# A change to a kernel

A Trainium2 kernel in raw Bass. Each change is traced through the code before it is run; then its result is given, and at the end why.

## The reference

~~~python
import numpy as np
import jax
import jax.numpy as jnp
def _softmax(x, axis=-1):
    return jax.nn.softmax(x, axis=axis)
def _gelu(x):
    return jax.nn.gelu(x, approximate=True)
def _silu(x):
    return jax.nn.silu(x)
def _sigmoid(x):
    return jax.nn.sigmoid(x)
def _layernorm(x, axis=-1, eps=1e-05):
    m = jnp.mean(x, axis=axis, keepdims=True)
    v = jnp.var(x, axis=axis, keepdims=True)
    return (x - m) / jnp.sqrt(v + eps)
def _scatter_add(tgt, idx, src, axis=0):
    return tgt.at[idx].add(src)
def _segment_sum(src, seg, n):
    return jax.ops.segment_sum(src, seg, n)
kernel_name = 'mk_rec_standalone_d1_rec_r8_c248be'
def setup_inputs(seed: int=0):
    np.random.seed(seed)
    _w = jnp.asarray
    def _rec_inputs():
        import jax
        import jax.numpy as jnp
        _rk = jax.random.key(seed)
        r_feature = -0.0002422 + 0.999987 * jax.random.normal(jax.random.fold_in(_rk, 1), (512, 200, 64), jnp.float32)
        return r_feature
    r_feature = _rec_inputs()
    def _L0_rec_setup():
        import jax, jax.numpy as jnp
        import numpy as np
        B, F, E = (256, 200, 64)
        key = jax.random.key(seed)
        k1, k2 = jax.random.split(key)
        feature = jax.random.normal(k1, (B, F, E), dtype=jnp.float32)
        weight = 0.01 * jax.random.normal(k2, (F, E, E), dtype=jnp.float32)
        return {'feature': feature, 'weight': weight}
    _L0_rec_all = _L0_rec_setup()
    _L0_rec_in = {k: v for k, v in _L0_rec_all.items() if k in ('weight',)}
    del _L0_rec_all
    return {'r_feature': r_feature, 'L0_rec_weight': _L0_rec_in['weight']}
def reference(r_feature, L0_rec_weight):
    import jax
    import jax.numpy as jnp
    def _L0_rec_ref(feature, weight):
        import jax, jax.numpy as jnp
        import numpy as np
        B, F, E = (256, 200, 64)
        bilinear = jnp.einsum('bie,ied->bid', feature, weight)
        out = jnp.einsum('bid,bjd->bij', bilinear, feature)
        return out
    y = _L0_rec_ref(r_feature, L0_rec_weight)
    return y
_drawn_inputs = setup_inputs
def setup_inputs(seed=0):
    import zlib
    import numpy as np
    out = dict(_drawn_inputs(seed))
    spreads = {}
    factors = {}
    for name, (base, spread) in spreads.items():
        noise = np.random.default_rng([zlib.crc32(name.encode()), seed]).standard_normal(out[name].shape)
        drawn = base * np.exp(spread * noise) if base else spread * noise
        out[name] = jnp.asarray(drawn.astype(out[name].dtype))
    for name, factor in factors.items():
        out[name] = (out[name] * factor).astype(out[name].dtype)
    return out
~~~

## The kernel

This version passes the check below.

~~~python
import concourse.bass as bass
from concourse import mybir
F32 = mybir.dt.float32
BATCH, FIELDS, EMB = 512, 200, 64
GROUPS = 4
HALVES = 2
QUADS = BATCH // GROUPS // 4
HALF_SAMPLES = 2 * QUADS
CHUNK, CHUNKS = 64, 3
TAIL, TAIL_FIRST, TAIL_TILE = 8, 192, 32
PART = FIELDS // 2
PIECES = 8
PIECE_QUADS = QUADS // PIECES
PART0_LOADS = 8
BANK = 512
BANK_PAIRS = 4
BANK_FIELDS = BANK // HALF_SAMPLES
MIX_FIELDS = 2 * BANK_FIELDS
MIX_UNITS = CHUNK // MIX_FIELDS
TILES = QUADS // 4
MIX_AFTER = (1, 3, 5, 6)
TAIL_MIX_AFTER = 6
LAST_WAITED = MIX_AFTER[(PART - CHUNK) // MIX_FIELDS]
TAIL_AFTER = (2, 4)
SLOTS = 6
STRIPS = 2
STRIP_STORES = STRIPS * 16
W_OWN = FIELDS // 2
OWN_FIELDS = MIX_FIELDS // 2
W_CUTS = [OWN_FIELDS * n for n in range(MIX_UNITS)] + [CHUNK // 2, CHUNK, W_OWN]
def own_index(field):
    unit, r = divmod(field, MIX_FIELDS)
    own = min(MIX_FIELDS, FIELDS - unit * MIX_FIELDS) // 2
    return r // own, unit * OWN_FIELDS + r % own
def half_rows(h):
    return slice(h * EMB, (h + 1) * EMB)
def next_chunk(g, c):
    return (g, c + 1) if c + 1 < CHUNKS else (g + 1, 0)
def walk(score, tail, mix, tail_mix):
    n = 0
    for m in range(MIX_UNITS):
        mix(n, 0, 0, m)
        n += 1
    for g in range(GROUPS):
        for c in range(CHUNKS):
            for t in range(TILES):
                for u in range(2):
                    score(n, g, c, t, u)
                    n += 1
                if c == 1 and t in TAIL_AFTER:
                    tail(n, g, TAIL_AFTER.index(t))
                    n += 1
                to, chunk = next_chunk(g, c)
                if t in MIX_AFTER and to < GROUPS:
                    mix(n, to, chunk, MIX_AFTER.index(t))
                    n += 1
                if c == 0 and t == TAIL_MIX_AFTER:
                    tail_mix(n, g)
                    n += 1
def count_copies():
    copies, readers, number, tiles = [], [], {}, []
    def add(n, act, dve, banks, *key):
        a, d = copies[-1] if copies else (0, 0)
        copies.append((a + act, d + dve))
        readers.append(banks)
        number[key] = n
    def score(n, g, c, t, u):
        add(n, u == 0, u == 1, ((u,), (u,)), "score", g, c, t, u)
        if u == 1:
            tiles.append(("score", g, c, t))
    def tail(n, g, e):
        add(n, e == 0, e == 1, ((e,), (e,)), "tail", g, e)
        if e == 1:
            tiles.append(("tail", g))
    def mix(n, g, c, m):
        add(n, 1 if m % 2 == 0 else 2, 2 if m % 2 == 0 else 1, ((m % 2,), (1 - m % 2,)), "mix", g, c, m)
    def tail_mix(n, g):
        add(n, 1, 1, ((0, 1), ()), "tail_mix", g)
    walk(score, tail, mix, tail_mix)
    return copies, readers, number, tiles
COPIES, READERS, NUMBER, OUT_TILES = count_copies()
TILE_OF = {tile: k for k, tile in enumerate(OUT_TILES)}
def build(nc, x, weight, out, out_tail):
    sb = lambda name, shape: nc.alloc_sbuf_tensor(name, shape, F32)
    w_sb = sb("w_sb", [128, 2, W_OWN, EMB])
    x_sb = sb("x_sb", [128, 3, QUADS, PART, 2])
    mixed = sb("mixed", [128, 2, QUADS, CHUNK, 2])
    tails = sb("tails", [128, QUADS, 2 * TAIL_TILE // (2 * TAIL), HALVES, TAIL])
    tile = sb("tile", [128, SLOTS, 2, HALVES, 2 * FIELDS])
    psum = nc.alloc_psum_tensor("psum", [128, 2 * BANK_PAIRS, BANK], F32)
    sem = nc.alloc_semaphore
    zeroed = sem("zeroed")
    w_loaded = [sem(f"w_loaded{n}") for n in range(len(W_CUTS) - 1)]
    w_crossed = [sem("w_crossed_act"), sem("w_crossed_dve"), sem("w_crossed_pool")]
    part0_loaded = [sem(f"part0_loaded{b}") for b in range(2)]
    part1_loaded = [sem(f"part1_loaded{p}") for p in range(PIECES)]
    unit_ready = sem("unit_ready")
    copied = [sem("copied_act"), sem("copied_dve")]
    slot_out = [sem(f"slot_out{s}") for s in range(SLOTS)]
    def load_part0(eng, g, n):
        size = QUADS // PART0_LOADS
        quads = slice(n * size, (n + 1) * size)
        eng.dma_start(x_sb[:, 2 * (g % 2), quads], x[g, 0, :, quads]).then_inc(part0_loaded[g % 2], 16)
    def load_part1(eng, g, p):
        quads = slice(p * PIECE_QUADS, (p + 1) * PIECE_QUADS)
        eng.dma_start(x_sb[:, 1, quads], x[g, 1, :, quads]).then_inc(part1_loaded[p], 16)
    with nc.Block() as block:
        @block.sync
        def _(sp):
            def load_w(n):
                own = slice(W_CUTS[n], W_CUTS[n + 1])
                sp.dma_start(w_sb[:, 0, own, :], weight[:, own, :]).then_inc(w_loaded[n], 16)
            for n in range(PART0_LOADS):
                load_part0(sp, 0, n)
            for n in range(MIX_UNITS):
                load_w(n)
            for p in range(PIECES):
                load_part1(sp, 0, p)
            for n in range(MIX_UNITS, len(W_CUTS) - 1):
                load_w(n)
            for k, (kind, g, *rest) in enumerate(OUT_TILES):
                to = out_tail[g] if kind == "tail" else out[g, rest[0], rest[1]]
                for e in range(2):
                    n = NUMBER[("tail", g, e) if kind == "tail" else ("score", g, *rest, e)]
                    sp.wait_ge(copied[e], COPIES[n][e])
                for i in range(STRIPS):
                    sp.dma_start(to[i::STRIPS], tile[i::STRIPS, k % SLOTS]).then_inc(slot_out[k % SLOTS], 16)
                if kind == "score" and g + 1 < GROUPS:
                    c, t = rest
                    if c == 0:
                        load_part0(sp, g + 1, t)
                    if c == CHUNKS - 1:
                        load_part1(sp, g + 1, t)
            for s in range(SLOTS):
                sp.wait_ge(slot_out[s], STRIP_STORES * len(range(s, len(OUT_TILES), SLOTS)))
        @block.gpsimd
        def _(pool):
            nc.gpsimd.memset(tails[:], 0.0).then_inc(zeroed, 1)
            done = 0
            units = list(range(MIX_UNITS, CHUNKS * MIX_UNITS))
            for unit in units[:MIX_UNITS] + [CHUNKS * MIX_UNITS] + units[MIX_UNITS:]:
                own = slice(unit * OWN_FIELDS, min((unit + 1) * OWN_FIELDS, W_OWN))
                pool.wait_ge(w_loaded[MIX_UNITS if unit < 2 * MIX_UNITS else MIX_UNITS + 1], 16)
                for h in range(HALVES):
                    if done:
                        pool.wait_ge(w_crossed[2], done)
                    nc.gpsimd.tensor_copy(w_sb[half_rows(h), 1, own, :], w_sb[half_rows(1 - h), 0, own, :]).then_inc(
                        w_crossed[2], 1)
                    done += 1
        @block.tensor
        def _(pe):
            def wait_bank(n, b):
                old = n - BANK_PAIRS
                if old >= 0:
                    for e in READERS[old][b]:
                        if b == 0 or e not in READERS[old][0]:
                            pe.wait_ge(copied[e], COPIES[old][e])
            def wait_copies(n):
                for e in range(2):
                    pe.wait_ge(copied[e], COPIES[n][e])
            def wait_part0(g):
                pe.wait_ge(part0_loaded[g % 2], 16 * PART0_LOADS * (g // 2 + 1))
            def wait_part1(g, p):
                pe.wait_ge(part1_loaded[p], 16 * (g + 1))
            def w_field(h, field):
                own, place = own_index(field)
                return w_sb[half_rows(h), 0 if own == h else 1, place, :]
            def x_field(g, h, field):
                part = 1 if field >= PART else 2 * (g % 2)
                return x_sb[half_rows(h), part, :, field % PART, :]
            def x_sample(g, h, quad, pair):
                return x_sb[half_rows(h), g % 2:g % 2 + 2, quad, :, pair]
            def mix(n, g, c, m):
                first = c * CHUNK + m * MIX_FIELDS
                if c == 0 and m == 0:
                    wait_part0(g)
                if g == 0 and c == 0:
                    pe.wait_ge(w_loaded[m], 16)
                    for e in range(2):
                        pe.wait_ge(w_crossed[e], m + 1)
                elif g == 0:
                    pe.wait_ge(w_crossed[2], 2 * ((c - 1) * MIX_UNITS + m + 1 + (c > 1)))
                if first <= PART < first + MIX_FIELDS:
                    for p in range(MIX_AFTER[m] + 1, PIECES):
                        wait_part1(g, p)
                bank = n % BANK_PAIRS * 2
                for r in range(BANK_FIELDS):
                    for swap in range(2):
                        field = first + swap * BANK_FIELDS + r
                        if r == 0:
                            wait_bank(n, swap)
                        for h in range(HALVES):
                            last = nc.tensor.matmul(
                                psum[half_rows(h ^ swap), bank + swap, r * HALF_SAMPLES:(r + 1) * HALF_SAMPLES],
                                w_field(h, field), x_field(g, h, field), start=True, stop=True)
                last.then_inc(unit_ready, 1)
            def tail_mix(n, g):
                wait_bank(n, 0)
                if g == 0:
                    pe.wait_ge(w_crossed[2], 2 * (MIX_UNITS + 1))
                for r in range(TAIL):
                    for h in range(HALVES):
                        last = nc.tensor.matmul(
                            psum[half_rows(h), n % BANK_PAIRS * 2, r * HALF_SAMPLES:(r + 1) * HALF_SAMPLES],
                            w_field(h, TAIL_FIRST + r), x_field(g, h, TAIL_FIRST + r),
                            start=True, stop=True)
                last.then_inc(unit_ready, 1)
            def score(n, g, c, t, u):
                if t == 0 and u == 0:
                    wait_copies(NUMBER["mix", g, c, MIX_UNITS - 1])
                if c == 0 and u == 0 and t <= LAST_WAITED:
                    wait_part1(g, t)
                for a in range(2):
                    quad = 4 * t + 2 * u + a
                    for pair in range(2):
                        for h in range(HALVES):
                            if a == 0 and pair == 0:
                                wait_bank(n, h)
                            last = nc.tensor.matmul(
                                psum[half_rows(pair), n % BANK_PAIRS * 2 + h, a * FIELDS:(a + 1) * FIELDS],
                                mixed[half_rows(h), (CHUNKS * g + c) % 2, quad, :, pair],
                                x_sample(g, h, quad, pair), start=True, stop=True)
                last.then_inc(unit_ready, 1)
            def tail(n, g, e):
                if e == 0:
                    pe.wait_ge(zeroed, 1)
                    wait_copies(NUMBER["tail_mix", g])
                for half_unit in range(2):
                    wait_bank(n, half_unit)
                    for piece in range(2):
                        for pair in range(2):
                            for column in range(4):
                                quad = 16 * e + 8 * half_unit + 4 * piece + column
                                weights = tails[:, quad].rearrange("p b h r -> p (b h r)")
                                last = nc.tensor.matmul(
                                    psum[column * TAIL_TILE:(column + 1) * TAIL_TILE,
                                         n % BANK_PAIRS * 2 + half_unit, piece * FIELDS:(piece + 1) * FIELDS],
                                    weights[:, pair * TAIL_TILE:(pair + 1) * TAIL_TILE],
                                    x_sb[:, g % 2:g % 2 + 2, quad, :, pair], start=pair == 0, stop=pair == 1)
                last.then_inc(unit_ready, 1)
            walk(score, tail, mix, tail_mix)
        def copies(eng, copy, engine):
            def copy_tile(n, k):
                if k >= SLOTS:
                    eng.wait_ge(slot_out[k % SLOTS], STRIP_STORES * (k // SLOTS))
                bank = n % BANK_PAIRS * 2
                copy(tile[:, k % SLOTS, engine], psum[:, bank:bank + 2, 0:2 * FIELDS]).then_inc(copied[engine], 1)
            def score(n, g, c, t, u):
                if u == engine:
                    eng.wait_ge(unit_ready, n + 1)
                    copy_tile(n, TILE_OF["score", g, c, t])
            def tail(n, g, e):
                if e == engine:
                    eng.wait_ge(unit_ready, n + 1)
                    copy_tile(n, TILE_OF["tail", g])
            def mix(n, g, c, m):
                eng.wait_ge(unit_ready, n + 1)
                swap = (m + engine) % 2
                source = psum[:, n % BANK_PAIRS * 2 + swap, :].rearrange(
                    "p (r q s) -> p q r s", r=BANK_FIELDS, q=QUADS)
                first = m * MIX_FIELDS + swap * BANK_FIELDS
                to = mixed[:, (CHUNKS * g + c) % 2, :, first:first + BANK_FIELDS, :]
                if swap:
                    for h in range(HALVES):
                        copy(to[half_rows(h)], source[half_rows(1 - h)]).then_inc(copied[engine], 1)
                else:
                    copy(to, source).then_inc(copied[engine], 1)
            def tail_mix(n, g):
                eng.wait_ge(unit_ready, n + 1)
                eng.wait_ge(zeroed, 1)
                source = psum[half_rows(engine), n % BANK_PAIRS * 2, :].rearrange(
                    "p (r q b) -> p q b r", r=TAIL, q=QUADS)
                copy(tails[half_rows(engine), :, 0:4:3, engine, :], source).then_inc(copied[engine], 1)
            for n in range(MIX_UNITS):
                own = slice(n * OWN_FIELDS, (n + 1) * OWN_FIELDS)
                eng.wait_ge(w_loaded[n], 16)
                copy(w_sb[half_rows(engine), 1, own, :], w_sb[half_rows(1 - engine), 0, own, :]).then_inc(
                    w_crossed[engine], 1)
            walk(score, tail, mix, tail_mix)
        @block.scalar
        def _(act):
            copies(act, nc.scalar.copy, 0)
        @block.vector
        def _(dve):
            copies(dve, nc.vector.tensor_copy, 1)
def kernel(r_feature, L0_rec_weight):
    import numpy as np
    import concourse.bacc as bacc
    from concourse.bass_utils import run_bass_kernel_spmd
    x = np.asarray(r_feature).reshape(GROUPS, HALVES, QUADS, 2, 2, PART, EMB)
    x = np.ascontiguousarray(x.transpose(0, 4, 1, 6, 2, 5, 3)).reshape(GROUPS, 2, HALVES * EMB, QUADS, PART, 2)
    w = np.empty((HALVES, EMB, W_OWN, EMB), np.float32)
    for field in range(FIELDS):
        own, place = own_index(field)
        w[own, :, place] = np.asarray(L0_rec_weight)[field]
    w = w.reshape(HALVES * EMB, W_OWN, EMB)
    nc = bacc.Bacc("TRN2", target_bir_lowering=False, num_devices=1)
    args = [nc.dram_tensor("x_dram", x.shape, F32, kind="ExternalInput").ap(),
            nc.dram_tensor("w_dram", w.shape, F32, kind="ExternalInput").ap()]
    shapes = {"out_dram": (GROUPS, CHUNKS, TILES, 128, 2, HALVES, 2 * FIELDS),
              "out_tail_dram": (GROUPS, 128, 2, HALVES, 2 * FIELDS)}
    args += [nc.dram_tensor(n, s, F32, kind="ExternalOutput").ap() for n, s in shapes.items()]
    build(nc, *args)
    r = run_bass_kernel_spmd(nc, [{"x_dram": x, "w_dram": w}], core_ids=[0]).results[0]
    rows = r["out_dram"].reshape(GROUPS, CHUNKS, TILES, 2, CHUNK, 2, HALVES, 2, FIELDS)
    rows = rows.transpose(0, 6, 2, 5, 7, 3, 1, 4, 8).reshape(GROUPS, HALVES, HALF_SAMPLES, TAIL_FIRST, FIELDS)
    tail = r["out_tail_dram"].reshape(GROUPS, 4, 2, HALVES, TAIL, 2, 2, 2, FIELDS)
    tail = tail.transpose(0, 3, 5, 6, 7, 1, 2, 4, 8).reshape(GROUPS, HALVES, HALF_SAMPLES, TAIL, FIELDS)
    whole = np.concatenate([rows, tail], axis=3)
    whole[1::2] = np.concatenate([whole[1::2, ..., PART:], whole[1::2, ..., :PART]], axis=-1)
    return whole.reshape(BATCH, FIELDS, FIELDS)
~~~

## The check

Each version is built for the chip and then run in the instruction-level simulator with its race detector on. The run must end, and the outputs must be finite and agree with the reference within bounds. A version can fail by a data race, a semaphore race, a deadlock, NaN or inf, wrong values, a read of memory that it has not written, or a refusal by the build. The simulator fills memory that was never written with NaN and refuses most reads of bytes that still belong to an earlier tile. The race detector takes semaphore waits and drains, with what follows from them, as order. Queue order serves between TensorE's matmuls and transposes, except in the row-tile case below; on another engine it does not order a compute instruction's write after an earlier compute instruction's read, whatever the distance. It also counts as data races, when nothing orders them, two engines on one PSUM bank and 32-partition quadrant, reads included; two matmuls from different row tiles of one tiling mode into one bank and quadrant; and two Pool instructions in which different Q7 cores both read or both write the same 16 partitions, the cores being counted from each operand's start partition. A wait on an engine's compute instruction covers its earlier compute instructions. Most reads of SBUF or PSUM bytes last written under another tensor's name are refused, padding included.

## Change 1, to the kernel above

~~~diff
--- before.py
+++ after.py
@@ -22,8 +22,9 @@
 TAIL_MIX_AFTER = 6
 LAST_WAITED = MIX_AFTER[(PART - CHUNK) // MIX_FIELDS]
 TAIL_AFTER = (2, 4)
-SLOTS = 6
-STRIPS = 2
+SIDE = 2
+SLOTS = 3
+STRIPS = 4
 STRIP_STORES = STRIPS * 16
 W_OWN = FIELDS // 2
 OWN_FIELDS = MIX_FIELDS // 2
@@ -80,13 +81,17 @@
     return copies, readers, number, tiles
 COPIES, READERS, NUMBER, OUT_TILES = count_copies()
 TILE_OF = {tile: k for k, tile in enumerate(OUT_TILES)}
-def build(nc, x, weight, out, out_tail):
+PAIRS = len(OUT_TILES) // SIDE
+def tile_copies(tile, e):
+    kind, g, *rest = tile
+    return COPIES[NUMBER[(kind, g, *rest, e)]][e]
+def build(nc, x, weight, out):
     sb = lambda name, shape: nc.alloc_sbuf_tensor(name, shape, F32)
     w_sb = sb("w_sb", [128, 2, W_OWN, EMB])
     x_sb = sb("x_sb", [128, 3, QUADS, PART, 2])
     mixed = sb("mixed", [128, 2, QUADS, CHUNK, 2])
     tails = sb("tails", [128, QUADS, 2 * TAIL_TILE // (2 * TAIL), HALVES, TAIL])
-    tile = sb("tile", [128, SLOTS, 2, HALVES, 2 * FIELDS])
+    tile = sb("tile", [128, SLOTS, SIDE, 2, HALVES, 2 * FIELDS])
     psum = nc.alloc_psum_tensor("psum", [128, 2 * BANK_PAIRS, BANK], F32)
     sem = nc.alloc_semaphore
     zeroed = sem("zeroed")
@@ -118,21 +123,31 @@
                 load_part1(sp, 0, p)
             for n in range(MIX_UNITS, len(W_CUTS) - 1):
                 load_w(n)
-            for k, (kind, g, *rest) in enumerate(OUT_TILES):
-                to = out_tail[g] if kind == "tail" else out[g, rest[0], rest[1]]
-                for e in range(2):
-                    n = NUMBER[("tail", g, e) if kind == "tail" else ("score", g, *rest, e)]
-                    sp.wait_ge(copied[e], COPIES[n][e])
-                for i in range(STRIPS):
-                    sp.dma_start(to[i::STRIPS], tile[i::STRIPS, k % SLOTS]).then_inc(slot_out[k % SLOTS], 16)
-                if kind == "score" and g + 1 < GROUPS:
-                    c, t = rest
-                    if c == 0:
-                        load_part0(sp, g + 1, t)
-                    if c == CHUNKS - 1:
-                        load_part1(sp, g + 1, t)
+            for pair in range(PAIRS):
+                tiles = OUT_TILES[pair * SIDE:(pair + 1) * SIDE]
+                if pair < PAIRS - 1:
+                    for e in range(2):
+                        sp.wait_ge(copied[e], max(tile_copies(tiles[0], e), tile_copies(tiles[1], e)))
+                    for i in range(STRIPS):
+                        sp.dma_start(out[pair, i::STRIPS], tile[i::STRIPS, pair % SLOTS]).then_inc(
+                            slot_out[pair % SLOTS], 16)
+                else:
+                    for side in range(SIDE):
+                        for e in range(2):
+                            sp.wait_ge(copied[e], tile_copies(tiles[side], e))
+                        for i in range(STRIPS // SIDE):
+                            strip = slice(i, None, STRIPS // SIDE)
+                            sp.dma_start(out[pair, strip, side], tile[strip, pair % SLOTS, side]).then_inc(
+                                slot_out[pair % SLOTS], 16)
+                for kind, g, *rest in tiles:
+                    if kind == "score" and g + 1 < GROUPS:
+                        c, t = rest
+                        if c == 0:
+                            load_part0(sp, g + 1, t)
+                        if c == CHUNKS - 1:
+                            load_part1(sp, g + 1, t)
             for s in range(SLOTS):
-                sp.wait_ge(slot_out[s], STRIP_STORES * len(range(s, len(OUT_TILES), SLOTS)))
+                sp.wait_ge(slot_out[s], STRIP_STORES * len(range(s, PAIRS, SLOTS)))
         @block.gpsimd
         def _(pool):
             nc.gpsimd.memset(tails[:], 0.0).then_inc(zeroed, 1)
@@ -241,10 +256,11 @@
             walk(score, tail, mix, tail_mix)
         def copies(eng, copy, engine):
             def copy_tile(n, k):
-                if k >= SLOTS:
-                    eng.wait_ge(slot_out[k % SLOTS], STRIP_STORES * (k // SLOTS))
+                pair, side = divmod(k, SIDE)
+                if pair >= SLOTS:
+                    eng.wait_ge(slot_out[pair % SLOTS], STRIP_STORES * (pair // SLOTS))
                 bank = n % BANK_PAIRS * 2
-                copy(tile[:, k % SLOTS, engine], psum[:, bank:bank + 2, 0:2 * FIELDS]).then_inc(copied[engine], 1)
+                copy(tile[:, pair % SLOTS, side, engine], psum[:, bank:bank + 2, 0:2 * FIELDS]).then_inc(copied[engine], 1)
             def score(n, g, c, t, u):
                 if u == engine:
                     eng.wait_ge(unit_ready, n + 1)
@@ -297,14 +313,16 @@
     nc = bacc.Bacc("TRN2", target_bir_lowering=False, num_devices=1)
     args = [nc.dram_tensor("x_dram", x.shape, F32, kind="ExternalInput").ap(),
             nc.dram_tensor("w_dram", w.shape, F32, kind="ExternalInput").ap()]
-    shapes = {"out_dram": (GROUPS, CHUNKS, TILES, 128, 2, HALVES, 2 * FIELDS),
-              "out_tail_dram": (GROUPS, 128, 2, HALVES, 2 * FIELDS)}
-    args += [nc.dram_tensor(n, s, F32, kind="ExternalOutput").ap() for n, s in shapes.items()]
+    shape = (PAIRS, 128, SIDE, 2, HALVES, 2 * FIELDS)
+    args.append(nc.dram_tensor("out_dram", shape, F32, kind="ExternalOutput").ap())
     build(nc, *args)
     r = run_bass_kernel_spmd(nc, [{"x_dram": x, "w_dram": w}], core_ids=[0]).results[0]
-    rows = r["out_dram"].reshape(GROUPS, CHUNKS, TILES, 2, CHUNK, 2, HALVES, 2, FIELDS)
+    tiles = r["out_dram"].reshape(PAIRS, 128, SIDE, 2, HALVES, 2 * FIELDS).swapaxes(1, 2).reshape(
+        len(OUT_TILES), 128, 2, HALVES, 2 * FIELDS)
+    order = [TILE_OF["score", g, c, t] for g in range(GROUPS) for c in range(CHUNKS) for t in range(TILES)]
+    rows = tiles[order].reshape(GROUPS, CHUNKS, TILES, 2, CHUNK, 2, HALVES, 2, FIELDS)
     rows = rows.transpose(0, 6, 2, 5, 7, 3, 1, 4, 8).reshape(GROUPS, HALVES, HALF_SAMPLES, TAIL_FIRST, FIELDS)
-    tail = r["out_tail_dram"].reshape(GROUPS, 4, 2, HALVES, TAIL, 2, 2, 2, FIELDS)
+    tail = tiles[[TILE_OF["tail", g] for g in range(GROUPS)]].reshape(GROUPS, 4, 2, HALVES, TAIL, 2, 2, 2, FIELDS)
     tail = tail.transpose(0, 3, 5, 6, 7, 1, 2, 4, 8).reshape(GROUPS, HALVES, HALF_SAMPLES, TAIL, FIELDS)
     whole = np.concatenate([rows, tail], axis=3)
     whole[1::2] = np.concatenate([whole[1::2, ..., PART:], whole[1::2, ..., :PART]], axis=-1)
~~~

### Trace

1. Hunks in order.
 - Constants: `SIDE = 2`, `SLOTS` 6→3, `STRIPS` 2→4, so `STRIP_STORES` goes 32→64.
 - `PAIRS` and `tile_copies` are new; `build` loses `out_tail`.
 - `tile` becomes `[128, 3, 2, 2, 2, 400]`.
 - The sync loop goes by pair: one wait per engine, four strip stores on `slot_out[pair % 3]`, and a separate branch for the last pair. The `load_part0`/`load_part1` calls move after a pair. The final waits change.
 - `copy_tile` takes its slot and side from `divmod(k, 2)`.
 - Host: one output `(50, 128, 2, 2, 2, 400)`, with `order` and tail picks.

2. Counts. `QUADS` = 512/4/4 = 32, `TILES` = 8, and each group has 3*8+1 = 25 tiles. `OUT_TILES` has 100 entries, so `PAIRS` = 50 with nothing left over. Group 0 holds c=0 as tiles 0..7, c=1 t=0..4 as 8..12, the tail as 13, t=5..7 as 14..16, and c=2 as 17..24. The tails are tiles 13, 38, 63 and 88. The staging buffer was 6*2*2*400*4 = 38400 bytes per partition and is now 3*2*2*2*400*4 = 38400, so there is no growth.

3. Does the single wait cover both tiles? `max(tile_copies(tiles[0], e), tile_copies(tiles[1], e))` looks up `NUMBER[(kind, g, *rest, e)]`, the same keys as before: ("score", g, c, t, u) and ("tail", g, e). In pair 6 (tiles 12, 13) ACT copies the tail half after t=2, before its half of tile 12, while DVE copies both halves after t=4, score first. The larger count picks tile 12 for ACT and the tail for DVE. `COPIES` only grows along the walk and each `copied[e]` is raised by one engine, so the wait covers both copies. Closed by `max`.

4. Is a slot rewritten while its store still reads it? Pairs 0, 1 and 2 need no wait. Pair 3 (tiles 6, 7) waits `slot_out[0] >= 64`, which is four stores of 16. Pair 6 waits 128, and pair 49 waits `slot_out[1] >= 64*16 = 1024`, from pairs 1, 4, ..., 46, which are 16 pairs. Each threshold is the full sum of everything issued on that slot so far. The Trainium skill's DMA page warns that partial sums from two DMAs in flight can fill a smaller count; that cannot happen here, because the next pair's stores on the slot wait for both engines' copies, and those come after both engines' waits for the full sum. Each copier executes the wait on both sides of a pair, so the early tail is covered too.

5. Can the early tail half deadlock? ACT reaches tail 13 after tile 10 and needs pair 3, tiles 6 and 7. Tail 38 is pair 19 and needs pair 16, tiles 32 and 33; ACT is past tile 35, and DVE's copy of 33 precedes tile 38 in the walk. Tail 63 is pair 31 and needs pair 28 (56, 57), with 60 done. Tail 88 is pair 44 and needs pair 41 (82, 83), with 85 done. Every awaited store depends only on earlier copies. Sync reaches it through earlier pairs, whose tiles are also earlier. No cycle.

6. Do the delayed loads starve TensorE? For odd or straddling pairs the load waits for one later tile.
 - Pair 12 is tiles 24 = (0,2,7) and 25 = (1,0,0), so `load_part1(sp, 1, 7)` is issued only after tile 25 is copied. Tile 25 executes `wait_part1(g, t)` with t=0 only; that piece went out after pair 8 (tiles 16, 17).
 - Its `mixed` input comes from `mix` of group 1 chunk 0, fields 0..63, all in part 0. Those loads were issued after pairs 0..3.
 - Piece 7 is first awaited in `mix` m=2 of chunk 1, where 96 <= 100 < 112, after t=5, that is tile 30. Tile 25 comes earlier, so the load is out.
 - Group 1: `load_part0(2, 7)` follows pair 16 (32, 33) and is needed at `mix` after tile 43. Its part 1 pieces follow pairs 21..24, tiles 42..49, and tile 50 needs piece 0 only.
 - Pair 37 (74, 75) repeats pair 12 for group 3. No cycle.

7. Do the moved loads overwrite something still read? `load_part1` for piece p overwrites quads 4p..4p+3 of part 1. The last readers in group g are the scores of (g,2,p), and the `mix`, `tail_mix` and tail readers come earlier in the walk. Sync has waited for those scores' copies, which wait on `unit_ready`. For pair 12, `load_part0(sp, 2, 0)` overwrites group 0's buffer after tile 25 has been copied, past all reads of group 0. The loads only moved later, behind waits that include the old ones. Closed by the `sp.wait_ge(copied[e], ...)` before them.

8. Last pair: tiles 98 and 99, (3,2,6) and (3,2,7), slot 1. Side 0 waits for both engines' copies of 98, then issues two stores of 64 partitions; side 1 does the same for 99. That makes 4*16 = 64 again. The side 0 store reads only `tile[..., 1, 0]` while the copiers write `tile[..., 1, 1]`, 6400 separate bytes per partition.

9. Is there a semaphore race there? The side 0 stores raise `slot_out[1]` beyond 1024 while ACT or DVE may be executing the side 1 wait for 1024. Could those new increments stand in for a missing old one? They are issued after `copied[0]` and `copied[1]` show tile 98. Each engine's copy of 98 follows its own wait for 1024, so all 1024 old increments had landed before the new ones could start. The increments that meet the side 1 wait are therefore fixed, although the later increments overlap it in time. A `>=` wait that later increments overlap also occurs on `copied` and `unit_ready`, with the prefix equally fixed, though there one engine raises each semaphore. It closes by causality; some doubt stays about how strictly the detector treats it for DMA increments.

10. End counts. `len(range(s, 50, 3))` gives 17, 17, 16 for s=0, 1, 2, so the waits are 1088, 1088, 1024. Pairs 0..48 take slot 0, 1..49 slot 1, 2..47 slot 2. These match the stores issued.

11. Shapes and legality of the stores. `out[pair, i::4]` and `tile[i::4, pair % 3]` are both [32, 2, 2, 2, 400], with 3200 contiguous fp32 per partition and only dim 0 stepping partitions. That keeps to the Trainium skill's rule that SBUF partitions come from dim 0 alone. In the last pair both sides are [64, 2, 2, 400] and the side is an integer index. The four strips cover rows 0..127 once. The extra dimensions are contiguous and can collapse. Descriptor counts are tiny. The copy target `tile[:, slot, side, engine]` is [128, 2, 400] against `psum[:, bank:bank + 2, 0:400]`, same as before.

12. Unwritten data? Each tile has its u=0 half by ACT and its u=1 half by DVE in dimension `engine`; both are awaited before the store. PSUM bank waits use `COPIES`, `READERS` and `wait_bank`, which are untouched, and the number of copies per engine is unchanged.

13. Host layout. `reshape(50, 128, 2, ...)`, `swapaxes(1, 2)`, `reshape(100, 128, 2, 2, 400)` makes index 2*pair+side = k. `order` lists g, c, t in the nested order that the old output had, 96 tiles, and the following reshape is unchanged. Tail picks give [4, 128, ...] and 128 = 4*2*2*8. `build(nc, *args)` passes three tensors for x, weight and out. All values land where they did.

14. Weighing. No fault found. The riskiest new access is the last pair's side 0 store, issued while side 1 is still being filled. Its bytes are disjoint, and its increments are held back by `sp.wait_ge(copied[e], tile_copies(tiles[side], e))`. Next comes the delay of `load_part1(1, 7)` behind tile 25, closed by that tile's need of piece 0 alone. The forecast is a pass, the remaining doubt being a strict view of the wait in step 9.

Verdict before the run: it passes the check (chance of passing: 88 in 100).

### Result

The version passed the check. It also gave the right result on a Trainium2 chip.

## Why change 1 passed

A near version failed with a data race:

~~~text
RaceCondition: Single-core race (core 0)
WRITE(tile) without proper synchronization with prior op READ(tile) that updates slot_out0 to 80, but this WRITE only waited on slot_out0 >= 64. The prior op is SDMA packets on HWDGE queue of SP (qSPDynamicHW) engines 0,1,2,3,4,5,6,7,8,9,10,11,12,13,14,15 (#40 on engine 0).
Prior Instruction I-100 :  SP DMACopy wait:S[copied_dve]>=21 out=[dt.float32@out_dram_set+1228800:[[12800, 32], [1, 3200]]] in=[dt.float32@tile_set:[[38400, 32], [1, 3200]]] queue=qSPDynamicHW mode=Copy oob_is_err=True cce_op=AluOpType.bypass single_packet=False ant_dge_precooked=False  update:S[slot_out0]+=16
[cut]
~~~

From that version to this one:

~~~diff
--- before.py
+++ after.py
@@ -83,4 +83,7 @@
 TILE_OF = {tile: k for k, tile in enumerate(OUT_TILES)}
 PAIRS = len(OUT_TILES) // SIDE
+def tile_copies(tile, e):
+    kind, g, *rest = tile
+    return COPIES[NUMBER[(kind, g, *rest, e)]][e]
 def build(nc, x, weight, out):
     sb = lambda name, shape: nc.alloc_sbuf_tensor(name, shape, F32)
@@ -123,18 +126,18 @@
             for pair in range(PAIRS):
                 tiles = OUT_TILES[pair * SIDE:(pair + 1) * SIDE]
-                for side, (kind, g, *rest) in enumerate(tiles):
-                    if side == SIDE - 1 or pair == PAIRS - 1:
+                if pair < PAIRS - 1:
+                    for e in range(2):
+                        sp.wait_ge(copied[e], max(tile_copies(tiles[0], e), tile_copies(tiles[1], e)))
+                    for i in range(STRIPS):
+                        sp.dma_start(out[pair, i::STRIPS], tile[i::STRIPS, pair % SLOTS]).then_inc(
+                            slot_out[pair % SLOTS], 16)
+                else:
+                    for side in range(SIDE):
                         for e in range(2):
-                            n = NUMBER[("tail", g, e) if kind == "tail" else ("score", g, *rest, e)]
-                            sp.wait_ge(copied[e], COPIES[n][e])
-                    if pair == PAIRS - 1:
+                            sp.wait_ge(copied[e], tile_copies(tiles[side], e))
                         for i in range(STRIPS // SIDE):
                             strip = slice(i, None, STRIPS // SIDE)
                             sp.dma_start(out[pair, strip, side], tile[strip, pair % SLOTS, side]).then_inc(
                                 slot_out[pair % SLOTS], 16)
-                if pair < PAIRS - 1:
-                    for i in range(STRIPS):
-                        sp.dma_start(out[pair, i::STRIPS], tile[i::STRIPS, pair % SLOTS]).then_inc(
-                            slot_out[pair % SLOTS], 16)
                 for kind, g, *rest in tiles:
                     if kind == "score" and g + 1 < GROUPS:
@@ -255,5 +258,5 @@
             def copy_tile(n, k):
                 pair, side = divmod(k, SIDE)
-                if pair >= SLOTS and side == 0:
+                if pair >= SLOTS:
                     eng.wait_ge(slot_out[pair % SLOTS], STRIP_STORES * (pair // SLOTS))
                 bank = n % BANK_PAIRS * 2
~~~

The place most easily broken is pair 6, tiles 12 and 13. Tile 13 is group 0's tail, and ACT copies its half after t=2, before its half of tile 12. So ACT's first write into that slot 0 turn is on side 1. In this version `if pair >= SLOTS:` makes both sides wait, here for 64 * 2 = 128.

The near version waited only with `and side == 0`. Its message gives a store at offset 1228800 = 3 * 409600, which is pair 3's first strip, raising `slot_out0` from 64 to 80. The write had waited only for 64, pair 3's own threshold. It is likely ACT's early tail copy, since the message does not name the writer. The rule is the message's: a compute engine's write needs a semaphore wait that covers the read of a prior store on SP's queue.

The same early tail opens a second hole. The near version's sync loop waited only for the last side: `copied[0]` at 26 for the tail, while tile 12's ACT half brings the count to 30. Pair 6's store could read that half too early. The `max(tile_copies(...), ...)` wait asks for 30. No run shows that hole by itself (not run alone).

The trace in hindsight. The forecast was right. Steps 3 and 4 decided it: `max` picks tile 12 for ACT, and the slot wait stands on both sides, "so the early tail is covered too".

Step 4 is false in "the full sum of everything issued on that slot so far": at pair 49's side 1, two side 0 stores may already be issued, so up to 1024 + 32 = 1056 against a wait of 1024. Step 9 handles this properly.

Step 6 is false in "For odd or straddling pairs": in any pair the first tile's load waits for the second tile, as `load_part0(sp, 1, 0)` in pair 0 waits for tile 1.

The result settles step 9's doubt: the detector accepted the side 1 wait with later increments in flight. Step 14 ranked the last pair as riskiest, while the near version broke at pair 6.

To carry over. When tiles that finish out of order are grouped into one slot, check on each engine which tile of the group is written first and which last: the slot wait must precede the first write, and the store must wait for the larger copy count.
